# A change to a kernel

A Trainium2 kernel in Tile for eight cores. Each change is traced through the code before it is run; then its result is given, and at the end why.

## The inputs

From the reference program:

~~~python
kernel_name = 'mk_macaron_d1_jaxref_r4_faade3'
~~~

The reference program's inputs, by name, type and shape, before any split over the cores:

~~~text
L0_attn_x: bfloat16 [2, 1024, 512]
L0_attn_Wq: bfloat16 [512, 512]
L0_attn_Wk: bfloat16 [128, 512]
L0_attn_Wv: bfloat16 [128, 512]
L0_attn_Wo: bfloat16 [512, 512]
L0_ffn_gate_w: bfloat16 [512, 8]
L0_ffn_sw1: bfloat16 [512, 704]
L0_ffn_sw2: bfloat16 [704, 512]
L0_ffn_sw3: bfloat16 [512, 704]
L0_ffn_rw1: bfloat16 [8, 512, 352]
L0_ffn_rw2: bfloat16 [8, 352, 512]
L0_ffn_rw3: bfloat16 [8, 512, 352]
~~~

## The kernel

This version passes the check below. Parts that the changes do not touch are left out, as marked.

~~~python
import ml_dtypes
import numpy as np
import concourse.bass as bass
import concourse.tile as tile
from concourse import mybir
from concourse.kernels.custom_comms.operand import DstId, remote_transfer
from concourse.libnrt import (
    TRN2_NUM_CORES_PER_NODE,
    PhysicalAddress,
    get_dma_mask_from_physical,
    logical_to_physical_core_id,
)
F16 = mybir.dt.float16
BF16 = mybir.dt.bfloat16
F32 = mybir.dt.float32
U32 = mybir.dt.uint32
I32 = mybir.dt.int32
ACT = mybir.ActivationFunctionType
ALU = mybir.AluOpType
AX = mybir.AxisListType
P = 128
D = 512
NE = 8
FR = 352
FS = 704
CAP = 64
SL = 56
NH = 16
HD = 32
EPS = 1e-5
SHIFT = 1000.0
SUM_LO, SUM_HI = 1e-27, 1e33
DOWN = -25.0
SCALE = HD ** -0.5
SPREAD = 3.2 / (0.8 * 0.8 * HD ** 0.5)
RSQRT_SEED = float(0x5F3759DF)
def input_shard_spec():
    return {"L0_attn_x": ("core_a", ("core_b", "hbm"), None)}
def _masks(phys, targets, per):
    taken, out = 0, []
    for pd in targets:
        free = get_dma_mask_from_physical(phys, pd) & ~taken
        mask = sum(1 << e for e in [e for e in range(16) if free >> e & 1][:per])
        taken |= mask
        out.append((pd, mask))
    return out
def _plan(node_id_4):
    node = TRN2_NUM_CORES_PER_NODE
    phys_of = [logical_to_physical_core_id(lg, node_id_4, trn_type="TRN2") for lg in range(node)]
    progs = {}
    for lg, ps in enumerate(phys_of):
        first = lg - lg % 4
        peers = [(j, phys_of[first + (lg + j) % 4]) for j in (1, 2, 3)]
        kv = [(j, pd, m) for (j, _), (pd, m) in zip(peers, _masks(ps, [p for _, p in peers], 5))]
        root = phys_of[lg - lg % 8]
        progs[ps] = (lg % 8, kv, (root, get_dma_mask_from_physical(ps, root)))
    return progs
def _arms(tc, engines):
    same = _plan(0) == _plan(1)
    n = TRN2_NUM_CORES_PER_NODE
    for arm in tc.SwitchCoreId(engines, n=n if same else 4 * n):
        yield _plan(arm.node_id_4 & 1)[arm.pa.phys]
def _dst(pd):
    pa = PhysicalAddress.from_phys(pd)
    return [DstId(rid=pa.rid, pnc=pa.pnc)]
def _consts():
    c16 = np.zeros((P, 128 * 2 + CAP), np.float16)
    c16[:, 0:128] = np.eye(128)
    c16[:, 128:256] = np.triu(np.ones((128, 128)), 1)
    c16[:, 256 : 256 + CAP] = SHIFT + np.where(np.arange(CAP) < SL, np.arange(CAP), -SHIFT / 2)[None, :]
    cb = np.zeros((P, 388), ml_dtypes.bfloat16)
    cb[:, 0:128] = np.eye(128)
    cb[:, 128:256] = 1.0
    cb[:, 256:384] = 2.0 * np.eye(128)
    cb[:, 384:388] = np.repeat(np.eye(4), 32, axis=0)
    return c16, cb
def _rope():
    inv = 1.0 / 10000.0 ** (np.arange(0, HD, 2, dtype=np.float32) / HD)
    fr = np.arange(1024, dtype=np.float32)[:, None] * inv[None, :]
    c, s = np.cos(fr), np.sin(fr)
    t = np.concatenate([c, c, -s, s], 1).astype(np.float16)
    return t.reshape(4, 2, P, 64).transpose(0, 2, 1, 3).copy()
class K:
    def __init__(self, tc, ins, outs):
        self.tc, self.nc, self.ins, self.outs = tc, tc.nc, ins, outs
    def load(self):
        tc, nc, ins = self.tc, self.nc, self.ins
        w = self.w
        self.wz = w.tile([P, 512], BF16, name="wz")
        nc.vector.memset(self.wz[:], 0.0)
        self.x = w.tile([P, 2, D], BF16, name="x")
# ... lines 92 to 96 left out
        self.c16 = w.tile([P, c16.shape[1]], F16, name="c16t")
        self.cb = w.tile([P, 388], BF16, name="cbt")
        self.rope = w.tile([P, 2, 64], F16, name="ropet")
# ... lines 100 to 102 left out
        self.epsc = w.tile([P, 3], F32, name="epsc")
        nc.vector.memset(self.epsc[:], EPS)
        self.down_c = w.tile([P, 1], F32, name="down_c")
# ... lines 106 to 108 left out
        self.gw = w.tile([P, 4, NE], BF16, name="gw")
# ... lines 110 to 112 left out
        self.idf, self.tri, self.iota = self.c16[:, 0:128], self.c16[:, 128:256], self.c16[:, 256 : 256 + CAP]
        self.idb, self.ones, self.id2 = self.cb[:, 0:128], self.cb[:, 128:256], self.cb[:, 256:384]
        self.i8 = w.tile([P, NE], F32, name="i8")
        nc.gpsimd.iota(self.i8[:], [[1, NE]], base=0, channel_multiplier=0, allow_small_or_imprecise_dtypes=True)
        self.wsh = w.tile([P, 4 * 2 * FS + 64], BF16, name="wsh")
# ... lines 118 to 121 left out
        self.w2s = w.tile([P, 6, D], BF16, name="w2s")
# ... lines 123 to 125 left out
        self.wa = w.tile([P, 14, D], BF16, tag="wa", name="wa")
        self.hb = [w.tile([P, 3, 2, CAP], F16, name=f"h{i}") for i in range(6)]
        self.hi = 0
        for h in self.hb:
            nc.gpsimd.memset(h[:, :, :, SL:CAP], 0.0)
        WE = 4 * 2 * FR
        self.weA = w.tile([P, NE, WE + 32], BF16, name="weA")
        self.w2A = w.tile([P, NE, 3, D], BF16, name="w2A")
# ... lines 134 to 147 left out
        self.wqT = w.tile([P, 4, 768], BF16, tag="wqT", name="wqT")
        self.woT = None
    def warm(self, n):
        ps = self.psum.tile([P, 512], F32, tag="mm", name="ps_warm")
        for _ in range(n):
            self.nc.tensor.matmul(ps[:], self.wz[:, 0:128], self.wz[:], start=True, stop=True, skip_group_check=True)
    def qkv_weights(self, c):
        nc, psum = self.nc, self.psum
        ps = psum.tile([P, 4, 128], BF16, tag="big" if c % 2 else "mm", name="ps_wt")
        for k in range(4):
            nc.tensor.transpose(ps[:, k, :], self.wa[:, c, k * 128 : (k + 1) * 128], self.idb)
        if c < 4:
            a, b = c // 2, c % 2
            dst = self.wqT[:, :, 0:512].rearrange("p k (a r b d) -> p k a r b d", a=2, r=4, b=2)[:, :, a, :, b, :]
            src = ps[:].rearrange("p k (r d) -> p k r d", r=4)
        else:
            dst, src = self.wqT[:, :, c * 128 : (c + 1) * 128], ps[:]
        if c % 2:
            nc.scalar.copy(dst, src)
        else:
            nc.vector.tensor_copy(dst, src)
    def out_weights(self, c):
        nc, psum = self.nc, self.psum
        if self.woT is None:
            self.woT = self.w.tile([P, 4, 768], BF16, tag="wqT", name="woT")[:, :, 0:D]
        ps = psum.tile([P, 4, 128], BF16, tag="mm", name="ps_wt")
        for k in range(4):
            nc.tensor.transpose(ps[:, k, :], self.wa[:, 6 + c, k * 128 : (k + 1) * 128], self.idb)
        nc.vector.tensor_copy(self.woT[:, :, c * 128 : (c + 1) * 128], ps[:])
    def rsqrt(self, var, n, pre):
        nc, s = self.nc, self.small
        ve = s.tile([P, 2], F32, tag="ve", name="ve")
        nh = s.tile([P, 2], F32, tag="nh", name="nh")
        yi = s.tile([P, 2], I32, tag="yi", name="yi")
        ya = s.tile([P, 2], F32, tag="ya", name="ya")
        rstd = s.tile([P, 2], F32, tag="rstd", name="rstd")
# ... lines 184 to 199 left out
    def stats(self, src, mv):
        nc, s = self.nc, self.small
        st = s.tile([P, 6], F32, tag="st", name="st")
        nc.vector.bn_stats(st[:], src)
        nc.vector.bn_aggr(mv, st[:])
    def evac(self, out, ps):
        if self.act_busy:
            self.nc.vector.tensor_copy(out, ps)
        else:
            self.nc.scalar.copy(out, ps)
    def transpose4(self, out, src, ident, dt, eng, tag="mm"):
        nc = self.nc
        ps = self.psum.tile([P, 4, 128], dt, tag=tag, name="ps_t")
        v = src.rearrange("p (m c) -> p c m", c=4)
        for k in range(4):
            nc.tensor.transpose(ps[:, k, :], v[:, k, :], ident)
        if eng == "act":
            nc.scalar.copy(out, ps[:])
        else:
            nc.vector.tensor_copy(out, ps[:])
    def ffn_state(self):
        m, w = self.mid, self.w
        return {
            "mask": m.tile([P, 2, NE], BF16, tag="mask", name="mask"),
            "p": w.tile([P, 2, NE, CAP], F16, tag="p", name="p"),
            "pt": w.tile([P, 2, 4, P], F16, tag="pt", name="pt"),
            "cw": m.tile([P, 2, NE], F16, tag="cwh", name="cwh"),
            "cws": m.tile([P, 2, 4], F32, tag="cws", name="cws"),
            "xT": m.tile([P, 4, 2, P], F16, tag="xT", name="xT"),
            "xg": w.tile([P, 4, NE, 2, SL], F16, tag="xg", name="xg"),
            "hs": m.tile([P, 6, 2, P], F16, tag="hs", name="hs"),
            "acc": [None, None],
            "fl": w.tile([P, 48], F32, tag="fl", name="fl"),
# ... lines 233 to 235 left out
    def gate_a(self, f, t, lg):
        nc, s = self.nc, self.small
        mx = s.tile([P, 8], F32, tag="mx", name="mx")
        ix = s.tile([P, 8], U32, tag="ix", name="ix")
        nc.vector.max(mx[:], lg[:])
        nc.vector.max_index(ix[:], mx[:], lg[:])
        nmx = s.tile([P, 1], F32, tag="nmx", name="nmx")
        nc.vector.tensor_scalar(nmx[:], mx[:, 0:1], -1.0, None, ALU.mult)
        ex = s.tile([P, 8], F32, tag="ex", name="ex")
        sm = s.tile([P, 1], F32, tag="sm", name="sm")
        nc.scalar.activation(ex[:], lg[:], ACT.Exp, bias=nmx[:], accum_out=sm[:])
        m0 = s.tile([P, 8], F32, tag="m0", name="m0")
# ... lines 248 to 251 left out
    def gate_b(self, f, t):
        nc, s, psum = self.nc, self.small, self.psum
        mask = f["mask"]
        pp = psum.tile([P, 8], F32, tag="mm", name="ps_pos")
        nc.tensor.matmul(pp[:], self.tri, mask[:, t, :], start=True, stop=True)
        pos = s.tile([P, 8], F32, tag="pos", name="pos")
# ... lines 258 to 261 left out
        nc.vector.tensor_scalar(f["fl"][:, t * NE : t * NE + NE], pos[:], SHIFT + SL - 0.5, None, ALU.is_lt)
# ... lines 263 to 265 left out
    def gate_c(self, f, t):
        self.gate_pt(f, t)
        self.gate_cw(f, t)
    def gate_pt(self, f, t):
        pt = self.psum.tile([P, 4, P], F16, tag="mm", name="ps_pw")
        for q in range(4):
            self.nc.tensor.transpose(pt[:, q, :], f["p"][:, t, 2 * q : 2 * q + 2, :], self.idf)
        self.evac(f["pt"][:, t], pt[:])
    def gate_cw(self, f, t):
        pf = f["p"][:, t]
        cp = self.psum.tile([P, 4, 2], F32, tag="mm", name="ps_cw")
        for q in range(4):
            self.nc.tensor.matmul(cp[:, q, :], pf[:, 2 * q : 2 * q + 2, :], f["cw"][:, t, 2 * q : 2 * q + 2], start=True, stop=True)
        for b in range(2):
            self.evac(f["cws"][b * 64 : b * 64 + 64, t, :], cp[b * 64 : b * 64 + 64, :, b])
    def gather(self, f, t, xn, c, tag="mm"):
        nc, psum = self.nc, self.psum
        ps = psum.tile([P, NE, SL], F32, tag=tag, name="ps_xg")
        nc.tensor.matmul(ps[:], xn[:, t, :].rearrange("p (m c) -> p c m", c=4)[:, c, :], f["p"][:, t, :, 0:SL], start=True, stop=True)
        dst = f["xg"][:, c, :, t, :]
        self.evac(dst, ps[:])
    def gu_tile(self, nt, width, tag=None):
        if nt == 2:
            gu = self.psum.tile([P, 2, 512], F32, tag="big", name="ps_gu")
            return gu[:, 0, 0:width], gu[:, 1, 0:width]
        gu = self.psum.tile([P, 512], F32, tag=tag or ("mm" if self.act_busy else "big"), name="ps_gu")
        return gu[:, 0:width], gu[:, width : 2 * width]
    def glu(self, out, g, u, width):
        nc, m = self.nc, self.mid
        th = m.tile([P, 512], F32, tag="th", bufs=4, name="th")
        nc.scalar.activation(th[:, 0:width], g, ACT.Tanh, scale=0.5)
        return lambda: self.glu_mul(out, g, u, th, width)
    def glu_mul(self, out, g, u, th, width):
        nc = self.nc
        nc.vector.scalar_tensor_tensor(th[:, 0:width], th[:, 0:width], 1.0, g, ALU.add, ALU.mult)
        tv = th[:, 0:width]
        if len(out.shape) == 4:
            j, k = out.shape[1], out.shape[2]
            tv, u = (v.rearrange("p (j k s) -> p j k s", j=j, k=k) for v in (tv, u))
        nc.vector.scalar_tensor_tensor(out, tv, 0.5, u, ALU.mult, ALU.mult)
# ... lines 306 to 312 left out
            def go():
                if q == 0:
                    state["gu"] = self.gu_tile(nt, w2)
                dst = state["gu"][q]
                for jj in range(2):
                    for c in range(4):
                        o = c * 2 * FS + q * FS + (grp * 2 + jj) * 128
                        nc.tensor.matmul(dst[:, jj * n : (jj + 1) * n], self.wsh[:, o : o + 128], f["xT"][:, c, t0 : t0 + nt, :], start=c == 0, stop=c == 3)
                if q == 1:
                    g, u = state["gu"]
                    return self.glu(f["hs"][:, 2 * grp : 2 * grp + 2, t0 : t0 + nt, :], g, u, w2)
            return go
        return [part(0), part(1)]
    def drain(self, units):
        for u in units:
            post = u() if u else None
            if post:
                post()
    def shared_down(self, f, t, start):
        nc = self.nc
        for j in range(6):
            kk = 128 if j < 5 else 64
            nc.tensor.matmul(f["acc"][t][:], f["hs"][0:kk, j, t, :], self.w2s[0:kk, j, :], start=start and j == 0, stop=False, skip_group_check=True)
    def up(self, f, ts, e, tag=None):
        nc, m = self.nc, self.mid
        nt, t0 = len(ts), ts[0]
        n = nt * SL
        g, u = self.gu_tile(nt, 3 * n, tag)
        for q, dst in enumerate((g, u)):
            for j in range(3):
                for c in range(4):
                    o = c * 2 * FR + q * FR + j * 128
                    nc.tensor.matmul(dst[:, j * n : (j + 1) * n], self.we[e][:, o : o + 128], f["xg"][:, c, e, t0 : t0 + nt, :], start=c == 0, stop=c == 3)
        if self.replay:
            h = f["hbuf"][e, ts[0]]
        else:
            h = self.hb[self.hi % len(self.hb)]
            self.hi += 1
        f.setdefault("hbuf", {})[e, ts[0]] = h
        for i, t in enumerate(ts):
            f["h"][e, t] = h[:, :, i, :]
        return self.glu(h[:, :, 0:nt, 0:SL], g, u, 3 * n)
    def down(self, f, t, q):
        nc, m = self.nc, self.mid
        yp = self.psum.tile([P, D], F32, tag="mm", name="ps_y")
# ... lines 358 to 362 left out
        y = m.tile([P, D], F16, tag="ye", bufs=3, name="ye")
        f["y"][q, t] = y
        if self.act_busy:
            nc.vector.tensor_scalar(y[:], yp[:], f["cws"][:, t, q : q + 1], None, ALU.mult)
        else:
            nc.scalar.mul(y[:], yp[:], f["cws"][:, t, q : q + 1])
    def scatter(self, f, t, q):
        self.nc.tensor.matmul(f["acc"][t][:], f["pt"][:, t, q, :], f["y"][q, t][:], start=False, stop=q == 3, skip_group_check=True)
    def run(self):
        tc, nc = self.tc, self.nc
        with (
            tc.tile_pool(name="w", bufs=1) as self.w,
            tc.tile_pool(name="mid", bufs=2) as self.mid,
            tc.tile_pool(name="small", bufs=3) as self.small,
            tc.tile_pool(name="psum", bufs=2, space=bass.MemoryType.PSUM) as self.psum,
        ):
            self.act_busy = self.replay = False
            self.load()
            self.warm(6)
            self.attn_tiles()
            with tc.manual_schedule(engines={mybir.EngineType.Activation}):
                self.ffn1()
            self.attention()
    def acc_tile(self, k):
        return self.psum.tile([P, D], F32, tag=f"acc{k}", bufs=1, name=f"acc{k}")
    def ffn1(self):
        nc, w, m, s, psum = self.nc, self.w, self.mid, self.small, self.psum
        x = self.x
        f = self.f1 = self.ffn_state()
        xn = m.tile([P, 2, D], F16, tag="xn", name="xn")
        xrT = w.tile([P, 4, 2, P], BF16, name="xrT")
        f["acc"] = [self.acc_tile(0), self.acc_tile(1)]
        mv = s.tile([P, 2, 2], F32, tag="mv", name="mv")
        for t in range(2):
            self.stats(x[:, t, :], mv[:, t, :])
        rstd = s.tile([P, 2], F32, tag="rstd", name="rstd")
# ... lines 399 to 408 left out
        csp = psum.tile([P, NE], F32, tag="mm", name="ps_cs")
        for c in range(4):
            nc.tensor.matmul(csp[:], self.ones, self.gw[:, c, :], start=c == 0, stop=c == 3)
        cs = s.tile([P, NE], F32, tag="cs", name="cs")
        nc.scalar.copy(cs[:], csp[:])
        px = psum.tile([P, 2, 4, P], F16, tag="mm", name="ps_t")
# ... lines 415 to 419 left out
        for t in range(2):
            lp = psum.tile([P, NE], F32, tag="mm", name="ps_lg")
            for c in range(4):
                nc.tensor.matmul(lp[:], xrT[:, c, t, :], self.gw[:, c, :], start=c == 0, stop=c == 3)
            nm = s.tile([P, 1], F32, tag="nm", name="nm")
            nc.vector.tensor_scalar(nm[:], mv[:, t, 0:1], -1.0, None, ALU.mult)
            lg = s.tile([P, 8], F32, tag="lg", name="lg")
# ... lines 427 to 441 left out
        with self.tc.manual_schedule(engines={mybir.EngineType.PE}):
            self.routed1(f)
            with self.guarded(f):
                self.overflow(f, self.add_acc)
    def routed1(self, f):
        ts = [0, 1]
        self.up(f, ts, 0)()
        self.up(f, ts, 1)()
        self.flag(f, 16)
        for q in range(4):
            if q < 3:
                self.up(f, ts, 2 * q + 2)()
            if q:
                self.scatter(f, 1, q - 1)
            if q == 0:
                self.fetch_flag(f, "over1")
            if q == 3:
                for c in (4, 5, 0, 1, 2, 3):
                    self.qkv_weights(c)
                self.key_scale()
            self.down(f, 0, q)
            if q < 3:
                self.up(f, ts, 2 * q + 3)()
                self.scatter(f, 0, q)
            self.down(f, 1, q)
        self.scatter(f, 0, 3)
        self.scatter(f, 1, 3)
    def attention(self):
        tc, nc, w, m, s = self.tc, self.nc, self.w, self.mid, self.small
        self.x1 = w.tile([P, 2, D], F32, name="x1")
        self.x2 = w.tile([P, 2, D], F32, name="x2")
        self.QT, self.qp, self.qh, self.y, self.yl = {}, {}, {}, {}, {}
        E = mybir.EngineType
        with tc.manual_schedule(engines={E.PE, E.DVE, E.Activation}):
            self.core()
        self.finish()
    def core(self):
        nc, m = self.nc, self.mid
        self.kv_project()
        self.xn3 = m.tile([P, 2, D], F16, tag="xn", name="xn3")
        self.f2 = self.ffn_state()
        self.q_rot(0, 0)
        self.q_tr(0, 0)
        self.q_rot(0, 1)
        self.act_busy = True
        def second():
            self.q_tr(0, 1)
            nc.vector.tensor_scalar(self.x1[:, 1, :], self.f1["acc"][1][:], 0.5, None, ALU.mult)
        def q_vec(t, a):
            self.q_ev(t, a, False)
            self.q_rot(t, a)
        todo = [None, second]
        for a in range(2):
            todo += [lambda a=a: self.q_pe(1, a), lambda a=a: q_vec(1, a), None, lambda a=a: self.q_tr(1, a)]
        todo += [(lambda c=c: self.out_weights(c)) for c in range(4)]
        todo += [None] * (18 - len(todo))
        on = self.on = [m.tile([P, 4, 4, 32], F16, tag="on", name=f"on{t}") for t in range(2)]
        a, b = self.tail(0, on[0]), self.tail(1, on[1])
        inner = "proj_a proj_b norm_a norm_b - - norm_t route g00 GB g01 GA0 GA1 g10".split()
        todo += [a.get(n) for n in inner]
        for u in self.attend(on, todo):
            p = u() if u else None
            if p:
                p()
        self.early_hint("redo2")
        self.act_busy = False
        self.play({"a": a, "b": b}, self.PLAN, [("a", n) for n in inner if n != "-"])
    PLAN = (
        "a.g11 ~a.GP1 b.proj_a !a.GP1 a.g20 ~a.g21 b.proj_b !a.g21 a.PT ~a.U0 a.CW ~a.M2 b.st !a.U0 b.norm_a a.SD ~a.U1 ~a.U3 b.norm_b b.norm_t W !a.M2 !a.U1 "
        "W ~b.route !a.U3 !b.route a.D0 ~a.U4 ~a.U5 !a.U4 b.GB a.D1 !a.U5 b.GP0 a.S0 F a.U6 a.D2 L a.S1 b.GP1 a.U7 b.PT b.CW a.S2 a.D3 b.g00 b.g01 a.S3 X b.g10 b.g11 "
        "b.U0 b.g20 b.g21 b.U1 a.R b.SD b.U2 b.D0 b.U3 b.U4 b.S0 b.U5 b.D1 b.U6 b.S1 b.U7 b.D2 b.S2 b.DL"
    )
    def play(self, sets, plan, done):
        held = {}
        for tok in plan.split():
            if tok == "W":
                self.nc.tensor.matmul(self.f2["acc"][1][:], self.wz[:, 0:128], self.wz[:], start=True, stop=True, skip_group_check=True)
                continue
            if tok[0] == "!":
                held.pop(tok[1:])()
                continue
            if tok == "F":
                self.flag(self.f2, 48)
                continue
            if tok == "L":
                self.fetch_flag(self.f2, "redo2")
                continue
            if tok == "X":
                assert not held
                with self.guarded(self.f2):
                    self.redo(sets, done)
                continue
            k, name = tok.lstrip("~").split(".")
            done.append((k, name))
            post = sets[k][name]()
            if tok[0] == "~":
                held[k + "." + name] = post
            elif post:
                post()
        assert not held
    def tail(self, t, on):
        nc, m, s, psum = self.nc, self.mid, self.small, self.psum
        f, x1, x2, xn3 = self.f2, self.x1, self.x2, self.xn3
        st = {}
        def proj_a():
            po = psum.tile([P, 4, P], F16, tag="mm", name="ps_ot")
            of = on[:].rearrange("p v r d -> p (v r d)")
            for c in range(4):
                nc.tensor.transpose(po[:, c, :], of[:, c * 128 : (c + 1) * 128], self.idf)
            st["oT"] = m.tile([P, 4, P], F16, tag="oT", name="oT")
            self.evac(st["oT"][:], po[:])
        def proj_b():
            ap = psum.tile([P, D], F32, tag="mm", name="ps_ao")
            for c in range(4):
                nc.tensor.matmul(ap[:], st["oT"][:, c, :], self.woT[:, c, :], start=c == 0, stop=c == 3)
            def post():
                nc.vector.tensor_tensor(x2[:, t, :], ap[:], x1[:, t, :], ALU.add)
                if self.act_busy or self.replay:
                    measure()
            return post
        def measure():
            st["mv"] = s.tile([P, 2], F32, tag="mv1", name="mv1")
            self.stats(x2[:, t, :], st["mv"][:])
        def norm_a():
            st["rstd"] = self.rsqrt(st["mv"][:, 1:2], 1, 1.0)
        def norm_b():
            nc.vector.tensor_scalar(xn3[:, t, :], x2[:, t, :], st["mv"][:, 0:1], st["rstd"][:, 0:1], ALU.subtract, ALU.mult)
        def norm_t():
            if f["acc"][t] is None:
                f["acc"][t] = self.acc_tile(t)
            self.transpose4(f["xT"][:, :, t, :], xn3[:, t, :], self.idf, F16, "dve" if self.act_busy else "act")
        def route():
            lp = psum.tile([P, NE], F32, tag="mm", name="ps_lg")
            for c in range(4):
                nc.tensor.matmul(lp[:], f["xT"][:, c, t, :], self.gw[:, c, :], start=c == 0, stop=c == 3)
            def post():
                lg = s.tile([P, 8], F32, tag="lg", name="lg")
                nc.vector.tensor_copy(lg[:], lp[:])
                self.gate_a(f, t, lg)
            return post
        def result():
            self.result(f, t)
# ... lines 584 to 603 left out
    def gather_pair(self, f, t, xn, c):
        nc = self.nc
        ps = self.psum.tile([P, 2, 512], F32, tag="big", name="ps_xg")
        v = xn[:, t, :].rearrange("p (m c) -> p c m", c=4)
        for i in range(2):
            nc.tensor.matmul(ps[:, i, 0 : NE * SL], v[:, c + i, :], f["p"][:, t, :, 0:SL], start=True, stop=True)
        return lambda: nc.scalar.copy(f["xg"][:, c : c + 2, :, t, :], ps[:, :, 0 : NE * SL].rearrange("p c (e s) -> p c e s", e=NE))
    def attn_tiles(self):
        nc, w = self.nc, self.w
        self.KW, self.VW = 512, 8 * 33
        self.kvm = w.tile([P, self.KW + self.VW], F16, name="kvm")
        self.kva = w.tile([P, 3, self.KW + self.VW], F16, name="kva")
        self.kaug = w.tile([P, 2, 4, 64], F16, name="kaug")
        self.qaug = w.tile([P, 2, 16, 64], F16, name="qaug")
        self.vv = self.kvm[:, self.KW :].rearrange("p (t v d) -> p t v d", t=2, v=4)
        nc.gpsimd.memset(self.kaug[:], 0.0)
        nc.gpsimd.memset(self.kaug[:, :, :, 32:33], 1.0)
        nc.gpsimd.memset(self.qaug[:], 0.0)
        nc.gpsimd.memset(self.vv[:, :, :, 32:33], 1.0)
    def key_scale(self):
        nc, s = self.nc, self.small
        k1 = s.tile([P, 1], F32, tag="k1", name="k1")
        nc.vector.tensor_reduce(k1[:], self.wa[:, 4, :], AX.X, ALU.add, apply_absolute_value=True)
        kb = s.tile([P, 4], BF16, tag="kb", name="kb")
        nc.vector.tensor_scalar(kb[:], self.cb[:, 384:388], k1[:], None, ALU.mult)
        kk = self.psum.tile([P, 4], F32, tag="mm", name="ps_ks")
        nc.tensor.matmul(kk[:], self.ones, kb[:], start=True, stop=True)
        self.ks = self.w.tile([P, 4], F32, name="ks")
        nc.vector.tensor_scalar(self.ks[:], kk[:], -SPREAD / (HD * D ** 0.5), None, ALU.mult)
    def kv_project(self):
        nc, m, s, psum = self.nc, self.mid, self.small, self.psum
        acc = self.f1["acc"]
        KW = self.KW
        kaug, kvm = self.kaug, self.kvm
        xc = m.tile([P, 2, D], F16, tag="xn", name="xc")
        self.xcT = m.tile([P, 2, 4, P], F16, tag="xcT", bufs=1, name="xcT")
        mv = s.tile([P, 2, 2], F32, tag="mv", name="mv2")
        nm = s.tile([P, 2], F32, tag="nm2", name="nm2")
# ... lines 642 to 647 left out
        kp = psum.tile([P, 2, 512], F32, tag="big", name="ps_k")
        vp = psum.tile([P, 2, 512], F32, tag="big", name="ps_v")
        for t in range(2):
            px = psum.tile([P, 4, P], F16, tag="mm", name="ps_xc")
# ... lines 652 to 661 left out
        kh = m.tile([P, 2, 128], F16, tag="kh", name="kh")
# ... lines 663 to 667 left out
        r1 = m.tile([P, 2, 4, 32], F16, tag="r1k", name="r1k")
        r2 = m.tile([P, 2, 4, 2, 16], F16, tag="r2k", name="r2k")
# ... lines 670 to 677 left out
        pk = psum.tile([P, 2, 2, P], F16, tag="big", name="ps_kt")
# ... lines 679 to 686 left out
    def q_pe(self, t, a):
        nc = self.nc
        qp = self.psum.tile([P, 256], F32, tag="mm", name="ps_q")
        for c in range(4):
            nc.tensor.matmul(qp[:], self.xcT[:, t, c, :], self.wqT[:, c, a * 256 : a * 256 + 256], start=c == 0, stop=c == 3)
        self.qp[t, a] = qp
    def q_ev(self, t, a, act):
        nc, qp = self.nc, self.qp[t, a]
        qh = self.qh[t, a] = self.mid.tile([P, 256], F16, tag="qh", name="qh")
        if act:
            nc.scalar.mul(qh[:], qp[:], self.rstd[:, t : t + 1])
        else:
            nc.vector.tensor_scalar(qh[:], qp[:], self.rstd[:, t : t + 1], None, ALU.mult)
    def q_rot(self, t, a):
        nc, s = self.nc, self.small
        qaug, qh = self.qaug, self.qh[t, a]
        hd = slice(a * 8, a * 8 + 8)
        self.rotate(qh[:], 8, t, qaug[:, t, hd, 0:32])
        qs = s.tile([P, 8], F32, tag="qs", name="qs")
        nc.vector.tensor_reduce(qs[:], qaug[:, t, hd, 0:32], AX.X, ALU.add, apply_absolute_value=True)
        nc.vector.tensor_tensor(
            qaug[:, t, hd, 32].rearrange("p (r b) -> p r b", b=2),
            qs[:].rearrange("p (r b) -> p r b", b=2),
            self.ks[:, 2 * a : 2 * a + 2].unsqueeze(1).broadcast_to([P, 4, 2]),
            ALU.mult,
        )
    def q_tr(self, t, a):
        nc, w, psum = self.nc, self.w, self.psum
        pq = psum.tile([P, 4, P], F16, tag="mm", name="ps_qt")
        for i in range(4):
            nc.tensor.transpose(pq[:, i, :], self.qaug[:, t, a * 8 + 2 * i : a * 8 + 2 * i + 2, :], self.idf)
        qt = w.tile([P, 4, P], F16, name=f"qT{t}{a}")
        nc.vector.tensor_copy(qt[:], pq[:])
        self.QT[t, a] = qt
    def divide(self, on, a, op):
        nc = self.nc
        rl = self.small.tile([P, 8], F32, tag="rl", name="rl")
        nc.vector.reciprocal(rl[:], op[:, :, 32])
        nc.vector.tensor_tensor(
            on[:, 2 * a : 2 * a + 2].rearrange("p b r d -> p (b r) d"), op[:, :, 0:32], rl[:].unsqueeze(2).broadcast_to([P, 8, 32]), ALU.mult
        )
    def flag(self, f, n):
        nc, s = self.nc, self.small
        mn = s.tile([P, 1], BF16, tag="fmn", name="fmn")
        nc.vector.tensor_reduce(mn[:], f["fl"][:, 0:n], AX.X, ALU.min)
        ps = self.psum.tile([P, 1], F32, tag="mm", name="ps_fl")
        nc.tensor.matmul(ps[:], self.ones, mn[:], start=True, stop=True)
        f["bad"] = self.w.tile([P, 1], I32, name=f"bad{n}")
        nc.vector.tensor_scalar(f["bad"][:], ps[:], -1.0, float(P), ALU.mult, ALU.add)
    def fetch_flag(self, f, label):
        E = mybir.EngineType
        f["rv"] = self.nc.values_load(f["bad"][0:1, 0:1])
        f["label"] = label
        if f is self.f1:
            self.tc.mark_branch_hint_location(label, f["rv"], engines=[E.PE])
    def early_hint(self, label):
        E = mybir.EngineType
        rv = self.nc.values_load(self.f1["bad"][0:1, 0:1], engines=(E.PE,))
        self.tc.mark_branch_hint_location(label, rv, engines=[E.PE])
    def guarded(self, f):
        return self.tc.If(f["rv"] > 0, preferred_fallthrough_block=True, label=f["label"])
    def overflow(self, f, add):
        nc, m, s = self.nc, self.mid, self.small
        for t in range(2):
            cwo = s.tile([P, NE], F32, tag="cwo", name="cwo")
            nc.vector.tensor_scalar(cwo[:], f["fl"][:, t * NE : t * NE + NE], -1.0, 1.0, ALU.mult, ALU.add)
            nc.vector.tensor_tensor(cwo[:], cwo[:], f["cw"][:, t, :], ALU.mult)
            with self.tc.For_i(0, NE) as e:
                wv = self.weA[:, bass.ds(e, 1), :].rearrange("p a f -> p (a f)")
                w2 = self.w2A[:, bass.ds(e, 1), :, :].rearrange("p a j d -> p (a j) d")
                gu = self.psum.tile([P, 2, 512], F32, tag="big", name="ps_gd")
                for q in range(2):
                    for j in range(3):
                        for c in range(4):
                            o = c * 2 * FR + q * FR + j * 128
                            nc.tensor.matmul(gu[:, q, j * 128 : j * 128 + 128], wv[:, o : o + 128], f["xT"][:, c, t, :], start=c == 0, stop=c == 3)
                h = m.tile([P, 3, P], F16, tag="hd", bufs=1, name="hd")
                self.glu(h[:].rearrange("p j s -> p (j s)"), gu[:, 0, 0:384], gu[:, 1, 0:384], 384)()
                yp = self.psum.tile([P, D], F32, tag="mm", name="ps_yd")
                for j in range(3):
                    kk = 128 if j < 2 else 96
                    nc.tensor.matmul(yp[:], h[0:kk, j, :], w2[0:kk, j, :], start=j == 0, stop=j == 2)
                add(t, cwo[:, bass.ds(e, 1)], yp)
    def add_acc(self, t, cwo, yp):
        nc = self.nc
        y = self.mid.tile([P, D], F16, tag="ye", bufs=3, name="yd")
        nc.vector.tensor_scalar(y[:], yp[:], cwo, None, ALU.mult)
        nc.tensor.matmul(self.f1["acc"][t][:], self.idf, y[:], start=False, stop=False, skip_group_check=True)
    def add_x2(self, t, cwo, yp):
        nc = self.nc
        yd = self.mid.tile([P, 512], F32, tag="th", bufs=4, name="yd2")
        nc.vector.tensor_scalar(yd[:], yp[:], cwo, 0.5, ALU.mult, ALU.mult)
        nc.vector.tensor_tensor(self.x2[:, t, :], self.x2[:, t, :], yd[:], ALU.add)
    def exact_attention(self, t, on):
        nc, m, s = self.nc, self.mid, self.small
        kvs = [self.kvm[:]] + [self.kva[:, i, :] for i in range(3)]
        for a in range(2):
            op = self.psum.tile([P, 8, 33], F32, tag="mm", name="ps_ox")
            for b in range(2):
                for r in range(4):
                    sp = self.psum.tile([P, 2, 512], F32, tag="big", name="ps_sx")
                    rows = slice(b * 64, b * 64 + 32)
                    for i, kv in enumerate(kvs):
                        o = i % 2 * 256
                        nc.tensor.matmul(sp[:, i // 2, o : o + 256], self.QT[t, a][rows, r, :], kv[rows, a * 256 : a * 256 + 256], start=True, stop=True)
                    mx = s.tile([P, 1], F32, tag="xm", name="xm")
                    nc.vector.tensor_reduce(mx[:], sp[:].rearrange("p i k -> p (i k)"), AX.X, ALU.max)
                    nc.vector.tensor_scalar(mx[:], mx[:], -SCALE, None, ALU.mult)
                    px = m.tile([P, 2, 4, P], BF16, tag="pe", name="pe", bufs=4)
                    nc.scalar.activation(px[:].rearrange("p b r q -> p (b r q)"), sp[:].rearrange("p i k -> p (i k)"), ACT.Exp, scale=SCALE, bias=mx[:])
                    pT = m.tile([P, 2, 4, P], BF16, tag="pe", name="pe", bufs=4)
                    for i in range(2):
                        pt = self.psum.tile([P, 4, P], BF16, tag="mm", name="ps_px")
                        for k in range(4):
                            nc.tensor.transpose(pt[:, k, :], px[:, i, k, :], self.idb)
                        nc.vector.tensor_copy(pT[:, i], pt[:])
                    for k in range(8):
                        vo = self.KW + k % 2 * 132 + (2 * a + b) * 33
                        first = b == 0 and r == 0 and k == 0
                        nc.tensor.matmul(op[:, b * 4 + r, :], pT[:, k // 4, k % 4, :], kvs[k // 2][:, vo : vo + 33], start=first, stop=k == 7, skip_group_check=True)
            self.divide(on, a, op)
    def redo(self, sets, done):
        for t in range(2):
            self.exact_attention(t, self.on[t])
        self.replay = True
        for k, n in done:
            p = sets[k][n]()
            if p:
                p()
        self.replay = False
        self.overflow(self.f2, self.add_x2)
    def attend(self, on, todo):
        nc, m, s, psum = self.nc, self.mid, self.small, self.psum
        KW = self.KW
        ops = {}
        def step(t, a, kt):
            sl, tk = kt // 2, kt % 2
            kv = self.kvm[:] if sl == 0 else self.kva[:, sl - 1, :]
            if kt == 0:
                k = a if t == 0 else 1
                ops[t, a] = psum.tile([P, 8, 33], F32, tag=f"acc{k}", bufs=1, name="ps_o")
            sp = psum.tile([P, 2, 4 * P], F32, tag="big", name="ps_s")
            for b in range(2):
                o = a * 256 + tk * 128
                nc.tensor.matmul(sp[:, b, :], kv[b * 64 : b * 64 + 64, o : o + 128], self.QT[t, a][b * 64 : b * 64 + 64, :, :], start=True, stop=True)
            pe = m.tile([P, 2, 4, P], BF16, tag="pe", name="pe", bufs=4)
            nc.scalar.activation(pe[:].rearrange("p b r q -> p b (r q)"), sp[:], ACT.Exp, scale=SCALE, bias=self.down_c[:])
            return t, a, kt, kv, pe
        def values(t, a, kt, kv, pe):
            tk = kt % 2
            op = ops[t, a]
            for b in range(2):
                for r in range(4):
                    vo = KW + tk * 132 + (2 * a + b) * 33
                    first = kt == 0 and b == 0 and r == 0
                    nc.tensor.matmul(op[:, b * 4 + r, :], pe[:, b, r, :], kv[:, vo : vo + 33], start=first, stop=kt == 7, skip_group_check=True)
            if kt == 7:
                self.divide(on[t], a, op)
                cl = s.tile([P, 8], F32, tag="cl", name="cl")
                nc.vector.tensor_scalar(cl[:], op[:, :, 32], SUM_LO, SUM_HI, ALU.max, ALU.min)
                o = 16 + (2 * t + a) * 8
                nc.vector.tensor_tensor(self.f2["fl"][:, o : o + 8], cl[:], op[:, :, 32], ALU.is_equal)
        order = [(0, a, k) for a in range(2) for k in range(2)] + [(0, a, k) for a in range(2) for k in range(2, 8)]
        order += [(1, a, k) for a in range(2) for k in range(8)]
        hist = []
        for i, key in enumerate(order):
            hist.append(step(*key))
            if i >= 2:
                values(*hist[i - 2])
            u = todo.pop(0) if todo else None
            post = u() if u else None
            if u is None and i != 0:
                self.warm(1)
            if post:
                post()
        values(*hist[-2])
        values(*hist[-1])
        return todo
    def rotate(self, src, nh, t, dst):
        nc, m = self.nc, self.mid
        cos = self.rope[:, t, 0:32].unsqueeze(1).broadcast_to([P, nh, 32])
        sv = src.rearrange("p (h b d) -> p h b d", b=2, d=16)
        r1 = m.tile([P, nh, 32], F16, tag=f"r1_{nh}", name="r1")
        r2 = m.tile([P, nh, 2, 16], F16, tag=f"r2_{nh}", name="r2")
        nc.vector.tensor_tensor(r1[:], src.rearrange("p (h d) -> p h d", d=32), cos, ALU.mult)
        for b in range(2):
            sn = self.rope[:, t, 32 + b * 16 : 48 + b * 16].unsqueeze(1).broadcast_to([P, nh, 16])
            nc.vector.tensor_tensor(r2[:, :, b, :], sv[:, :, 1 - b, :], sn, ALU.mult)
        nc.vector.tensor_tensor(dst, r1[:], r2[:].rearrange("p h b d -> p h (b d)"), ALU.add)
# ... lines 876 to 888 left out
    def down_last(self, f, t):
        nc, m = self.nc, self.mid
        y = m.tile([P, D], F16, tag="ye", bufs=3, name="ye")
        for hf in range(2):
            yp = self.psum.tile([P, D], F32, tag="mm", name="ps_y")
# ... lines 894 to 899 left out
        for hf in range(2):
            cs = slice(hf * 256, hf * 256 + 256)
            nc.tensor.matmul(f["acc"][t][:, cs], f["pt"][:, t, 3, :], y[:, cs], start=False, stop=True, skip_group_check=True)
            self.yl[hf] = self.w.tile([P, 256], BF16, name=f"yl{hf}")
            nc.vector.scalar_tensor_tensor(self.yl[hf][:], f["acc"][t][:, cs], 0.5, self.x2[:, t, cs], ALU.mult, ALU.add)
    def result(self, f, t):
        self.y[t] = self.w.tile([P, D], BF16, name=f"y{t}")
        self.nc.vector.scalar_tensor_tensor(self.y[t][:], f["acc"][t][:], 0.5, self.x2[:, t, :], ALU.mult, ALU.add)
    def finish(self):
        tc, nc, w, y = self.tc, self.nc, self.w, self.y
        ya = w.tile([P, 14, D], BF16, tag="wa", name="yall")
# ... lines 911 to 927 left out
    def root_incs(self):
        progs = {r: bin(m[1]).count("1") for r, _, m in list(_plan(0).values())[:8]}
        return sum(v for r, v in progs.items() if r)
def kernel(tc: tile.TileContext, ins: dict, outs: list) -> None:
    K(tc, ins, outs).run()
~~~

## The check

Each version is built for the chip and then run in the instruction-level simulator with its race detector on. The run must end, and the outputs must be finite and agree with the reference within bounds. A version can fail by a data race, a semaphore race, a deadlock, NaN or inf, wrong values, a read of memory that it has not written, or a refusal by the build. The simulator fills memory that was never written with NaN and refuses most reads of bytes that still belong to an earlier tile. Tile gives a tile its slot at its first write; tiles of one tag take their slots in the order in which the code first writes them, while other ready work may be reordered; a deadlock over slots is found when the kernel is built.

## Change 1, to the kernel above

~~~diff
--- before.py
+++ after.py
@@ -377,6 +377,7 @@
             tc.tile_pool(name="psum", bufs=2, space=bass.MemoryType.PSUM) as self.psum,
         ):
             self.act_busy = self.replay = False
+            self.bad, self.rv = {}, {}
             self.load()
             self.warm(6)
             self.attn_tiles()
@@ -441,20 +442,20 @@
             self.shared_down(f, t, False)
         with self.tc.manual_schedule(engines={mybir.EngineType.PE}):
             self.routed1(f)
-            with self.guarded(f):
+            with self.guarded("over1"):
                 self.overflow(f, self.add_acc)
     def routed1(self, f):
         ts = [0, 1]
         self.up(f, ts, 0)()
         self.up(f, ts, 1)()
-        self.flag(f, 16)
+        self.flag(f, 0, 16, "over1")
         for q in range(4):
             if q < 3:
                 self.up(f, ts, 2 * q + 2)()
             if q:
                 self.scatter(f, 1, q - 1)
             if q == 0:
-                self.fetch_flag(f, "over1")
+                self.fetch("over1")
             if q == 3:
                 for c in (4, 5, 0, 1, 2, 3):
                     self.qkv_weights(c)
@@ -470,7 +471,8 @@
         tc, nc, w, m, s = self.tc, self.nc, self.w, self.mid, self.small
         self.x1 = w.tile([P, 2, D], F32, name="x1")
         self.x2 = w.tile([P, 2, D], F32, name="x2")
-        self.QT, self.qp, self.qh, self.y, self.yl = {}, {}, {}, {}, {}
+        self.qp, self.qh, self.y, self.yl = {}, {}, {}, {}
+        self.QT = w.tile([P, 2, 2, 4, P], F16, name="qT")
         E = mybir.EngineType
         with tc.manual_schedule(engines={E.PE, E.DVE, E.Activation}):
             self.core()
@@ -495,7 +497,8 @@
             todo += [lambda a=a: self.q_pe(1, a), lambda a=a: q_vec(1, a), None, lambda a=a: self.q_tr(1, a)]
         todo += [(lambda c=c: self.out_weights(c)) for c in range(4)]
         todo += [None] * (18 - len(todo))
-        on = self.on = [m.tile([P, 4, 4, 32], F16, tag="on", name=f"on{t}") for t in range(2)]
+        self.onA = m.tile([P, 4, 2, 4, 32], F16, tag="on", bufs=1, name="onA")
+        on = self.on = [self.onA[:, :, t] for t in range(2)]
         a, b = self.tail(0, on[0]), self.tail(1, on[1])
         inner = "proj_a proj_b norm_a norm_b - - norm_t route g00 GB g01 GA0 GA1 g10".split()
         todo += [a.get(n) for n in inner]
@@ -503,13 +506,12 @@
             p = u() if u else None
             if p:
                 p()
-        self.early_hint("redo2")
         self.act_busy = False
         self.play({"a": a, "b": b}, self.PLAN, [("a", n) for n in inner if n != "-"])
     PLAN = (
-        "a.g11 ~a.GP1 b.proj_a !a.GP1 a.g20 ~a.g21 b.proj_b !a.g21 a.PT ~a.U0 a.CW ~a.M2 b.st !a.U0 b.norm_a a.SD ~a.U1 ~a.U3 b.norm_b b.norm_t W !a.M2 !a.U1 "
-        "W ~b.route !a.U3 !b.route a.D0 ~a.U4 ~a.U5 !a.U4 b.GB a.D1 !a.U5 b.GP0 a.S0 F a.U6 a.D2 L a.S1 b.GP1 a.U7 b.PT b.CW a.S2 a.D3 b.g00 b.g01 a.S3 X b.g10 b.g11 "
-        "b.U0 b.g20 b.g21 b.U1 a.R b.SD b.U2 b.D0 b.U3 b.U4 b.S0 b.U5 b.D1 b.U6 b.S1 b.U7 b.D2 b.S2 b.DL"
+        "a.g11 ~a.GP1 Fs b.proj_a !a.GP1 a.g20 Ls a.g21 Xs b.proj_b a.PT ~a.U0 a.CW ~a.M2 b.st !a.U0 b.norm_a a.SD ~a.U1 ~a.U3 b.norm_b b.norm_t W !a.M2 !a.U1 "
+        "W ~b.route !a.U3 !b.route a.D0 ~a.U4 ~a.U5 !a.U4 b.GB a.D1 !a.U5 b.GP0 a.S0 a.U6 a.D2 Fo a.S1 b.GP1 a.U7 b.PT b.CW b.g00 b.g01 a.D3 a.S2 b.g10 b.g11 Lo a.S3 "
+        "b.U0 b.g20 b.g21 b.U1 Xo a.R b.SD b.U2 b.D0 b.U3 b.U4 b.S0 b.U5 b.D1 b.U6 b.S1 b.U7 b.D2 b.S2 b.DL"
     )
     def play(self, sets, plan, done):
         held = {}
@@ -520,16 +522,19 @@
             if tok[0] == "!":
                 held.pop(tok[1:])()
                 continue
-            if tok == "F":
-                self.flag(self.f2, 48)
+            if tok in ("Fs", "Fo"):
+                self.flag(self.f2, *((16, 48) if tok == "Fs" else (0, 16)), tok)
                 continue
-            if tok == "L":
-                self.fetch_flag(self.f2, "redo2")
+            if tok in ("Ls", "Lo"):
+                self.fetch("F" + tok[1])
                 continue
-            if tok == "X":
+            if tok in ("Xs", "Xo"):
                 assert not held
-                with self.guarded(self.f2):
-                    self.redo(sets, done)
+                with self.guarded("F" + tok[1]):
+                    if tok == "Xs":
+                        self.redo(sets, done)
+                    else:
+                        self.overflow(self.f2, self.add_x2)
                 continue
             k, name = tok.lstrip("~").split(".")
             done.append((k, name))
@@ -545,10 +550,10 @@
         st = {}
         def proj_a():
             po = psum.tile([P, 4, P], F16, tag="mm", name="ps_ot")
-            of = on[:].rearrange("p v r d -> p (v r d)")
             for c in range(4):
-                nc.tensor.transpose(po[:, c, :], of[:, c * 128 : (c + 1) * 128], self.idf)
-            st["oT"] = m.tile([P, 4, P], F16, tag="oT", name="oT")
+                nc.tensor.transpose(po[:, c, :], on[:, c].rearrange("p r d -> p (r d)"), self.idf)
+            if not self.replay:
+                st["oT"] = m.tile([P, 4, P], F16, tag="oT", name="oT")
             self.evac(st["oT"][:], po[:])
         def proj_b():
             ap = psum.tile([P, D], F32, tag="mm", name="ps_ao")
@@ -715,36 +720,29 @@
         pq = psum.tile([P, 4, P], F16, tag="mm", name="ps_qt")
         for i in range(4):
             nc.tensor.transpose(pq[:, i, :], self.qaug[:, t, a * 8 + 2 * i : a * 8 + 2 * i + 2, :], self.idf)
-        qt = w.tile([P, 4, P], F16, name=f"qT{t}{a}")
-        nc.vector.tensor_copy(qt[:], pq[:])
-        self.QT[t, a] = qt
+        nc.vector.tensor_copy(self.QT[:, a, t], pq[:])
     def divide(self, on, a, op):
         nc = self.nc
         rl = self.small.tile([P, 8], F32, tag="rl", name="rl")
         nc.vector.reciprocal(rl[:], op[:, :, 32])
         nc.vector.tensor_tensor(
-            on[:, 2 * a : 2 * a + 2].rearrange("p b r d -> p (b r) d"), op[:, :, 0:32], rl[:].unsqueeze(2).broadcast_to([P, 8, 32]), ALU.mult
+            on[:, 2 * a : 2 * a + 2],
+            op[:, :, 0:32].rearrange("p (b r) d -> p b r d", b=2),
+            rl[:].rearrange("p (b r) -> p b r", b=2).unsqueeze(3).broadcast_to([P, 2, 4, 32]),
+            ALU.mult,
         )
-    def flag(self, f, n):
+    def flag(self, f, lo, hi, label):
         nc, s = self.nc, self.small
         mn = s.tile([P, 1], BF16, tag="fmn", name="fmn")
-        nc.vector.tensor_reduce(mn[:], f["fl"][:, 0:n], AX.X, ALU.min)
+        nc.vector.tensor_reduce(mn[:], f["fl"][:, lo:hi], AX.X, ALU.min)
         ps = self.psum.tile([P, 1], F32, tag="mm", name="ps_fl")
         nc.tensor.matmul(ps[:], self.ones, mn[:], start=True, stop=True)
-        f["bad"] = self.w.tile([P, 1], I32, name=f"bad{n}")
-        nc.vector.tensor_scalar(f["bad"][:], ps[:], -1.0, float(P), ALU.mult, ALU.add)
-    def fetch_flag(self, f, label):
-        E = mybir.EngineType
-        f["rv"] = self.nc.values_load(f["bad"][0:1, 0:1])
-        f["label"] = label
-        if f is self.f1:
-            self.tc.mark_branch_hint_location(label, f["rv"], engines=[E.PE])
-    def early_hint(self, label):
-        E = mybir.EngineType
-        rv = self.nc.values_load(self.f1["bad"][0:1, 0:1], engines=(E.PE,))
-        self.tc.mark_branch_hint_location(label, rv, engines=[E.PE])
-    def guarded(self, f):
-        return self.tc.If(f["rv"] > 0, preferred_fallthrough_block=True, label=f["label"])
+        self.bad[label] = self.w.tile([P, 1], I32, name="bad_" + label)
+        nc.vector.tensor_scalar(self.bad[label][:], ps[:], -1.0, float(P), ALU.mult, ALU.add)
+    def fetch(self, label):
+        self.rv[label] = self.nc.values_load(self.bad[label][0:1, 0:1])
+    def guarded(self, label):
+        return self.tc.If(self.rv[label] > 0, preferred_fallthrough_block=True)
     def overflow(self, f, add):
         nc, m, s = self.nc, self.mid, self.small
         for t in range(2):
@@ -777,44 +775,50 @@
         yd = self.mid.tile([P, 512], F32, tag="th", bufs=4, name="yd2")
         nc.vector.tensor_scalar(yd[:], yp[:], cwo, 0.5, ALU.mult, ALU.mult)
         nc.vector.tensor_tensor(self.x2[:, t, :], self.x2[:, t, :], yd[:], ALU.add)
-    def exact_attention(self, t, on):
-        nc, m, s = self.nc, self.mid, self.small
+    def exact_attention(self):
+        nc, m, s, tc = self.nc, self.mid, self.small, self.tc
         kvs = [self.kvm[:]] + [self.kva[:, i, :] for i in range(3)]
-        for a in range(2):
-            op = self.psum.tile([P, 8, 33], F32, tag="mm", name="ps_ox")
-            for b in range(2):
-                for r in range(4):
+        qv = self.QT[:].rearrange("p a t r q -> p (a t r) q")
+        ov = self.onA[:].rearrange("p v t r d -> p v (t r) d")
+        qz = m.tile([P, 2, P], F16, tag="qz", bufs=1, name="qz")
+        nc.vector.memset(qz[:], 0.0)
+        with tc.For_i(0, 2) as a:
+            with tc.For_i(0, 8) as i:
+                for b in range(2):
                     sp = self.psum.tile([P, 2, 512], F32, tag="big", name="ps_sx")
                     rows = slice(b * 64, b * 64 + 32)
-                    for i, kv in enumerate(kvs):
-                        o = i % 2 * 256
-                        nc.tensor.matmul(sp[:, i // 2, o : o + 256], self.QT[t, a][rows, r, :], kv[rows, a * 256 : a * 256 + 256], start=True, stop=True)
+                    nc.vector.tensor_copy(qz[rows, b, :], qv[rows, bass.ds(a * 8 + i, 1), :].rearrange("p a q -> p (a q)"))
+                    for j, kv in enumerate(kvs):
+                        o = j % 2 * 256
+                        nc.tensor.matmul(sp[:, j // 2, o : o + 256], qz[:, b, :], kv[:, bass.ds(a * 256, 256)], start=True, stop=True)
                     mx = s.tile([P, 1], F32, tag="xm", name="xm")
-                    nc.vector.tensor_reduce(mx[:], sp[:].rearrange("p i k -> p (i k)"), AX.X, ALU.max)
+                    sv = sp[:].rearrange("p i k -> p (i k)")
+                    nc.vector.tensor_reduce(mx[:], sv, AX.X, ALU.max)
                     nc.vector.tensor_scalar(mx[:], mx[:], -SCALE, None, ALU.mult)
                     px = m.tile([P, 2, 4, P], BF16, tag="pe", name="pe", bufs=4)
-                    nc.scalar.activation(px[:].rearrange("p b r q -> p (b r q)"), sp[:].rearrange("p i k -> p (i k)"), ACT.Exp, scale=SCALE, bias=mx[:])
+                    nc.scalar.activation(px[:].rearrange("p b r q -> p (b r q)"), sv, ACT.Exp, scale=SCALE, bias=mx[:])
                     pT = m.tile([P, 2, 4, P], BF16, tag="pe", name="pe", bufs=4)
-                    for i in range(2):
+                    for j in range(2):
                         pt = self.psum.tile([P, 4, P], BF16, tag="mm", name="ps_px")
                         for k in range(4):
-                            nc.tensor.transpose(pt[:, k, :], px[:, i, k, :], self.idb)
-                        nc.vector.tensor_copy(pT[:, i], pt[:])
+                            nc.tensor.transpose(pt[:, k, :], px[:, j, k, :], self.idb)
+                        nc.vector.tensor_copy(pT[:, j], pt[:])
+                    op = self.psum.tile([P, 33], F32, tag="mm", name="ps_ox")
                     for k in range(8):
-                        vo = self.KW + k % 2 * 132 + (2 * a + b) * 33
-                        first = b == 0 and r == 0 and k == 0
-                        nc.tensor.matmul(op[:, b * 4 + r, :], pT[:, k // 4, k % 4, :], kvs[k // 2][:, vo : vo + 33], start=first, stop=k == 7, skip_group_check=True)
-            self.divide(on, a, op)
+                        v = kvs[k // 2][:, bass.ds(a * 66 + (self.KW + k % 2 * 132 + b * 33), 33)]
+                        nc.tensor.matmul(op[:], pT[:, k // 4, k % 4, :], v, start=k == 0, stop=k == 7)
+                    rl = s.tile([P, 1], F32, tag="rlx", name="rlx")
+                    nc.vector.reciprocal(rl[:], op[:, 32:33])
+                    dst = ov[:, bass.ds(a * 2 + b, 1), bass.ds(i, 1), :].rearrange("p v t d -> p (v t d)")
+                    nc.vector.tensor_scalar(dst, op[:, 0:32], rl[:], None, ALU.mult)
     def redo(self, sets, done):
-        for t in range(2):
-            self.exact_attention(t, self.on[t])
+        self.exact_attention()
         self.replay = True
         for k, n in done:
             p = sets[k][n]()
             if p:
                 p()
         self.replay = False
-        self.overflow(self.f2, self.add_x2)
     def attend(self, on, todo):
         nc, m, s, psum = self.nc, self.mid, self.small, self.psum
         KW = self.KW
@@ -828,7 +832,7 @@
             sp = psum.tile([P, 2, 4 * P], F32, tag="big", name="ps_s")
             for b in range(2):
                 o = a * 256 + tk * 128
-                nc.tensor.matmul(sp[:, b, :], kv[b * 64 : b * 64 + 64, o : o + 128], self.QT[t, a][b * 64 : b * 64 + 64, :, :], start=True, stop=True)
+                nc.tensor.matmul(sp[:, b, :], kv[b * 64 : b * 64 + 64, o : o + 128], self.QT[b * 64 : b * 64 + 64, a, t, :, :], start=True, stop=True)
             pe = m.tile([P, 2, 4, P], BF16, tag="pe", name="pe", bufs=4)
             nc.scalar.activation(pe[:].rearrange("p b r q -> p b (r q)"), sp[:], ACT.Exp, scale=SCALE, bias=self.down_c[:])
             return t, a, kt, kv, pe
~~~

### Trace

**1. Hunks, in order.**
- `run`: adds `self.bad, self.rv = {}, {}` before `load`.
- `ffn1`/`routed1`: flag, fetch and guard are keyed by "over1"; the column range 0:16 is explicit.
- `attention`: `QT` becomes one tile [P,2,2,4,P] F16 in pool `w`.
- `core`: one `onA` [P,4,2,4,32], tag "on", bufs=1; `on[t]` are views; `early_hint` goes.
- `PLAN`/`play`: F, L, X split into Fs/Ls/Xs (columns 16:48, redo) and Fo/Lo/Xo (0:16, overflow); `a.g21` no longer held; `a.D3`, `a.S2`, `a.S3`, `b.g10`, `b.g11` move.
- `proj_a`: slices `on[:, c]`; keeps `oT` on replay.
- `q_tr`, `divide`, `step`: new indexing.
- `flag`, `fetch`, `guarded`: new signatures; label and hint dropped.
- `exact_attention`: two nested `For_i`, new `qz`, per-head `op`.
- `redo`: no overflow inside.

**2. Names.** Could a key be missing? `self.flag(f, 0, 16, "over1")` fills `bad["over1"]`; `fetch("over1")` follows at q == 0, then `guarded("over1")`. In `play`, `tok` "Fs" is the label, and `"F" + tok[1]` gives "Fs" for both Ls and Xs; likewise "Fo". Plan order is Fs, Ls, Xs and later Fo, Lo, Xo. `self.bad` is set before `load`. No printed line still reads `f["bad"]`, `f["rv"]` or `f["label"]`. Names resolve.

**3. Flag bytes.** Columns 16:48 are written in `values` at `kt == 7`, `o = 16 + (2*t+a)*8`: 16, 24, 32, 40. The last, (1,1,7), comes from `values(*hist[-1])`, before `play`, so Fs has all 32. Columns 0:16 come from `gate_b`, `t*NE`. The wiring of GB is in a left-out part of `tail`; a.GB is in `inner` and b.GB stands well before Fo. Written before read under the printed names.

**4. `assert not held`.** At Xs: `~a.GP1` then `!a.GP1`; `a.g21` runs its post at once; held is empty. At Xo: U0, M2, U1, U3, b.route, U4, U5 are each popped before `a.S0`. Empty as well.

**5. QT layout.** `q_tr` writes `self.QT[:, a, t]`, a [P,4,128] block; `step` reads `self.QT[b*64:b*64+64, a, t, :, :]`. Same indices in the same order. Size: 2·2·4·128·2 = 4096 bytes, equal to four tiles of 1024. Is any block read early? (0,0) is transposed before `attend`; `second` is `todo[1]`, transposing (0,1), and step (0,1,0) is order index 2. For t=1, `q_tr(1,0)` is todo index 5 and `q_tr(1,1)` is index 9; order puts t=1 from index 16. Order closes it.

**6. onA and divide.** `on[t]` is [P,4,4,32] with steps 256, 32, 1. `on[:, 2a:2a+2]` gives [P,2,4,32]. The input `op[:, :, 0:32]` has steps 132, 33, 1; `rl` has 4, 1, 0. Is a three-free-dimension operand legal for a two-tensor Vector instruction? The Trainium skill's page on DVE scalar operands says the two-tensor layout carries three 3-D patterns, and its SBUF page keeps partitions separate, in a channel count. The free dimensions are 2, 4, 32: three, so it fits. Only one tensor input, `op`, is in PSUM. `proj_a` merges r,d with steps 32,1: contiguous. `onA` holds 2048 bytes, as two tiles of 1024 did.

**7. Early redo: state kept across the If.** On the path not taken, does Python state point at tiles written only inside the If? `done` at Xs is `inner`, then a.g11, a.GP1, b.proj_a, a.g20, a.g21. b.proj_a would rebind b's `oT`, which b.proj_b reads after Xs; `if not self.replay` keeps the original tile. a.proj_b's post calls `measure`, rebinding a's `mv`, then `rstd`; their printed readers, norm_a and norm_b of a, are all before Xs. `f["mask"]`, `f["p"]`, `f["cw"]`, `f["xT"]`, `f["xg"]`, `f["hs"]` are made once in `ffn_state`. `state["gu"]` is complete: both g1x and both g2x halves are in `done`. No `up` or `down` is in it, so `hbuf` is untouched. `acc[0]` is not None on replay. Left-out parts of `gate_a`, `gate_b` and `tail` cannot be checked. The printed state stays sound on both paths.

**8. Slots and engine order near Fs.** Could the matmul of `flag` stall? DVE: reduce to `mn`. PE: GP1's matmuls, `ps_fl`, then b.proj_a's transposes. DVE then reads `ps_fl`. GP1's "big" tile is evacuated by ACT at `!a.GP1`, before `a.g20` takes "big". Only "mm" tiles come between, each consumed by an earlier-coded instruction. No cycle.

**9. Later moves.** "ye" has three slots. Order: D0, D1, S0, D2, S1, D3, S2, S3. At D3 the live ones are D2's and D3's: two. `a.S3` carries stop at q == 3 and precedes `a.R`, and Xo precedes `a.R` too, so `x2[:,0]` has its additions first; `b.DL` is after Xo. Xo reads `f["xT"]` for both t, filled by a.norm_t and b.norm_t. b.U0 and b.U1 need the b gathers, and GP0, GP1 precede. `glu` posts finish before Xo, so "th" and "big" are free there.

**10. exact_attention, layout.** `qv` index is a·8 + t·4 + r; first trip a=0,i=0: block (0,0,0); middle a=1,i=3: index 11 = (1,0,3); last 15 = (1,1,3). `ov`: v = 2a+b, second index i = t·4+r, last (3,7). V columns: `a*66 + KW + k%2*132 + b*33` equals the earlier `(2a+b)*33` form; its last reaches 512+132+99+33 = 776, the tile's width. Scores now contract 128 rows; `qz` is memset to 0 and only rows b·64..+32 are filled, so the other rows contribute 0·kv. Are those kv rows written? `step` already reads rows 0:64 and 64:128 of the same columns on the ordinary path. Each `sp` bank holds two single matmuls that never accumulate across each other, which the bit clear of start does not hurt.

**11. Nested loops and dynamic operands.** `op` is a fresh "mm" tile with `start=k == 0`, stop at 7, read by reciprocal and `tensor_scalar`. `overflow` already uses a register-indexed loop inside an If for PE and DVE; nesting adds a second register. One shape is unusual: `ov[:, ds(...,1), ds(...,1), :].rearrange("p v t d -> p (v t d)")`. With steps 256, 32, 1 and sizes 1, 1, 32, t and d are contiguous; v's step is not 32·1, though its size is 1. The merged pattern has a true single-step meaning, 32 elements at step 1; whether the builder drops size-1 dimensions is not shown, so nothing rests on it.

**12. Space and removed waits.** `qz` adds 512 bytes, `bad_Fs`/`bad_Fo` replace one flag tile, `rlx` is tiny. Total cannot be formed. The removed hints carry no data; no wait on a data path leaves with them.

**13. Weighing.** No certain fault appears. The riskiest new access is b.proj_b reading `oT` after the early redo; `if not self.replay` closes it. Residual risk: the builder's treatment of the `dst` merge and nested loops. Forecast: the version should pass.

Verdict before the run: it passes the check (chance of passing: 77 in 100).

### Result

The version passed the check.

## Why change 1 passed

A near version read memory that it had not written, or went out of bounds:

~~~text
concourse.bass_interp.WorkerFailure: Worker process crashed during simulation: 1 (exit code 1), 2 (exit code 1), 3 (exit code 1), 4 (exit code 1), 5 (exit code 1), 6 (exit code 1), 7 (exit code 1), 8 (exit code 1)
Worker 1 raised RuntimeError: Attempt to read data for sbuf tensor oT_2508 (id: 231) accessed memory that's potentially conflicting with
- oT_2257 (line 555, id: 202)
~~~

From that version to this one:

~~~diff
--- before.py
+++ after.py
@@ -553,5 +553,6 @@
             for c in range(4):
                 nc.tensor.transpose(po[:, c, :], on[:, c].rearrange("p r d -> p (r d)"), self.idf)
-            st["oT"] = m.tile([P, 4, P], F16, tag="oT", name="oT")
+            if not self.replay:
+                st["oT"] = m.tile([P, 4, P], F16, tag="oT", name="oT")
             self.evac(st["oT"][:], po[:])
         def proj_b():
~~~

The risk is Python state carried across the early `If`. The plan now puts `Xs` between `b.proj_a` and `b.proj_b`, and at `Xs` the list `done` already holds `b.proj_a`. `redo` replays it while the kernel is traced, whatever the flag says at run time. `b.proj_b` then reads `st["oT"]` after the `If`.

In the near version `proj_a` always made a new tile, so that later read named the tile written only inside the `If`. With the branch skipped, nobody has written that tile, and its bytes still belong to an earlier `oT`. The message says so: reading `oT_2508` conflicts with `oT_2257`. Tag "oT" has two slots from `bufs=2`. The message does not name the reader, but in the printed code only `proj_b` reads `oT`, and a's replayed `proj_b` reads a tile written just before it inside the `If`. That leaves `b.proj_b` as the reader and the replay's tile for b as `oT_2508`.

`if not self.replay:` keeps the first tile and rewrites it, so either path leaves b's data under the name that is read. The rule, that most reads of bytes that still belong to an earlier tile are refused, is the check's, and such a refusal appears in the message.

Before the change the same unconditional line was safe because both `proj_b` units ran before `X`, so no reader of `oT` followed the guard. `mv` and `rstd` are rebound only for a, and their printed readers all come before or inside `Xs`.

On a chip. No chip run of this version is shown, and a pass in the simulator leaves that open.

The trace in hindsight. Step 7 decided it: it asked whether "Python state point at tiles written only inside the If", and closed b's `oT` with `if not self.replay`, the very line whose absence produced the near version's message. Step 3 (placing of GB) and step 7 (the gate halves and `state["gu"]`) leaned on left-out lines, and step 11 left open how the builder treats the `dst` merge and nested loops. The pass settles that the build accepts them. The near version's message implies that worker 1 skipped the redo branch, since a taken branch would have written `oT_2508`. Nothing shows that the passing run took it, so the values of the loop version of `exact_attention` stay unchecked on this evidence.

To carry over. When a guarded block that replays earlier steps is moved forward, check each Python name the replay rebinds: a reader after the block must not be left on a tile written only inside the branch.
